# Convolve phase: bf16 row parts, bf16 transposes through half-size PSUM tiles, and a shorter row split

A Trainium2 kernel in raw Bass, reviewed for correctness before it was run.

## The reference

~~~python
import numpy as np
import jax
import jax.numpy as jnp
def _softmax(x, axis=-1):
    return jax.nn.softmax(x, axis=axis)
def _gelu(x):
    return jax.nn.gelu(x, approximate=True)
def _silu(x):
    return jax.nn.silu(x)
def _sigmoid(x):
    return jax.nn.sigmoid(x)
def _layernorm(x, axis=-1, eps=1e-05):
    m = jnp.mean(x, axis=axis, keepdims=True)
    v = jnp.var(x, axis=axis, keepdims=True)
    return (x - m) / jnp.sqrt(v + eps)
def _scatter_add(tgt, idx, src, axis=0):
    return tgt.at[idx].add(src)
def _segment_sum(src, seg, n):
    return jax.ops.segment_sum(src, seg, n)
kernel_name = 'mk_metaformer_d2_conv_nhwc256_r4_540b03'
def setup_inputs(seed: int=0):
    np.random.seed(seed)
    _w = jnp.asarray
    def _rec_inputs():
        import jax
        import jax.numpy as jnp
        _gk = jax.random.key(seed)
        x = -0.000125 + 0.9999 * jax.random.normal(jax.random.fold_in(_gk, 1), (8, 32, 32, 64), jnp.float32)
        return x
    x = _rec_inputs()
    def _L0_conv_setup():
        import jax, jax.numpy as jnp
        import numpy as np
        B, H, W, C = (8, 32, 32, 64)
        key = jax.random.key(seed)
        k1, k2 = jax.random.split(key)
        x = jax.random.normal(k1, (B, H, W, C), dtype=jnp.float32)
        gamma = jax.random.normal(k2, (), dtype=jnp.float32)
        return {'x': x, 'gamma': gamma}
    _L0_conv_all = _L0_conv_setup()
    _L0_conv_in = {k: v for k, v in _L0_conv_all.items() if k in ('gamma',)}
    del _L0_conv_all
    def _L0_ffn_setup():
        import jax, jax.numpy as jnp
        import numpy as np
        D_MODEL = 64
        N_EXPERTS = 16
        HIDDEN = 128
        SCALE = 0.02
        key = jax.random.key(seed)
        ks = jax.random.split(key, 5)
        x = jax.random.normal(ks[0], (4, 2048, D_MODEL), dtype=jnp.float32)
        gate_w = jax.random.normal(ks[1], (D_MODEL, N_EXPERTS), dtype=jnp.float32) * SCALE
        gate_b = jnp.zeros((N_EXPERTS,), dtype=jnp.float32)
        w1 = jax.random.normal(ks[2], (N_EXPERTS, D_MODEL, HIDDEN), dtype=jnp.float32) * SCALE
        w2 = jax.random.normal(ks[3], (N_EXPERTS, D_MODEL, HIDDEN), dtype=jnp.float32) * SCALE
        w3 = jax.random.normal(ks[4], (N_EXPERTS, HIDDEN, D_MODEL), dtype=jnp.float32) * SCALE
        return {'x': x, 'gate_w': gate_w, 'gate_b': gate_b, 'w1': w1, 'w2': w2, 'w3': w3}
    _L0_ffn_all = _L0_ffn_setup()
    _L0_ffn_in = {k: v for k, v in _L0_ffn_all.items() if k in ('gate_w', 'gate_b', 'w1', 'w2', 'w3')}
    del _L0_ffn_all
    def _L1_conv_setup():
        import jax, jax.numpy as jnp
        import numpy as np
        H_CONST = 1.0
        def binarize(w, H=H_CONST):
            return jnp.where(w >= 0, H, -H).astype(w.dtype)
        key = jax.random.key(seed)
        k1, k2 = jax.random.split(key)
        x = jax.random.normal(k1, (32, 56, 56, 64), dtype=jnp.float32)
        kernel = jax.random.normal(k2, (3, 3, 64, 64), dtype=jnp.float32) * 0.05
        return {'x': x, 'kernel': kernel}
    _L1_conv_all = _L1_conv_setup()
    _L1_conv_in = {k: v for k, v in _L1_conv_all.items() if k in ('kernel',)}
    del _L1_conv_all
    def _L1_ffn_setup():
        import jax, jax.numpy as jnp
        import numpy as np
        B, N, D = (16, 1024, 64)
        NUM_EXPERTS, TOP_K, HEADS = (4, 2, 4)
        N_EDGES = 262144
        LN_EPS = 1e-05
        def _layernorm(x, g, b):
            mu = x.mean(-1, keepdims=True)
            var = ((x - mu) ** 2).mean(-1, keepdims=True)
            return (x - mu) * jax.lax.rsqrt(var + LN_EPS) * g + b
        def _forward(x, edge_index, W_gat, att_src, att_dst, b_gat, ln_gamma, ln_beta, W1, b1, W2, b2):
            Bc, Nc, Dc = x.shape
            M = Bc * Nc
            x_flat = x.reshape(M, Dc)
            h = (x_flat @ W_gat).reshape(M, HEADS, NUM_EXPERTS)
            loops = jnp.arange(M, dtype=edge_index.dtype)
            src = jnp.concatenate([edge_index[0], loops])
            dst = jnp.concatenate([edge_index[1], loops])
            a_src = (h * att_src).sum(-1)
            a_dst = (h * att_dst).sum(-1)
            e = jax.nn.leaky_relu(a_src[src] + a_dst[dst], negative_slope=0.2)
            e_max = jax.ops.segment_max(e, dst, num_segments=M)
            ee = jnp.exp(e - e_max[dst])
            denom = jax.ops.segment_sum(ee, dst, num_segments=M)
            alpha = ee / (denom[dst] + 1e-16)
            msg = h[src] * alpha[:, :, None]
            agg = jax.ops.segment_sum(msg, dst, num_segments=M).reshape(M, HEADS * NUM_EXPERTS) + b_gat
            scores = _layernorm(agg, ln_gamma, ln_beta).reshape(M, HEADS, NUM_EXPERTS).mean(1)
            scores = scores.reshape(Bc, Nc, NUM_EXPERTS)
            topk_s, topk_i = jax.lax.top_k(scores, TOP_K)
            w = jax.nn.softmax(topk_s, axis=-1)
            out = jnp.zeros_like(x)
            for ei in range(NUM_EXPERTS):
                g = jnp.where(topk_i == ei, w, 0.0).sum(-1)
                hh = jax.nn.gelu(x @ W1[ei] + b1[ei], approximate=False)
                out = out + g[..., None] * (hh @ W2[ei] + b2[ei])
            return out
        key = jax.random.key(seed)
        ks = jax.random.split(key, 8)
        s = 0.05
        return {'x': jax.random.normal(ks[0], (B, N, D), jnp.float32), 'W_gat': jax.random.normal(ks[1], (D, HEADS * NUM_EXPERTS), jnp.float32) * s, 'att_src': jax.random.normal(ks[2], (HEADS, NUM_EXPERTS), jnp.float32) * s, 'att_dst': jax.random.normal(ks[3], (HEADS, NUM_EXPERTS), jnp.float32) * s, 'b_gat': jnp.zeros((HEADS * NUM_EXPERTS,), jnp.float32), 'ln_gamma': jnp.ones((HEADS * NUM_EXPERTS,), jnp.float32), 'ln_beta': jnp.zeros((HEADS * NUM_EXPERTS,), jnp.float32), 'W1': jax.random.normal(ks[4], (NUM_EXPERTS, D, 2 * D), jnp.float32) * s, 'b1': jnp.zeros((NUM_EXPERTS, 2 * D), jnp.float32), 'W2': jax.random.normal(ks[5], (NUM_EXPERTS, 2 * D, D), jnp.float32) * s, 'b2': jnp.zeros((NUM_EXPERTS, D), jnp.float32), 'edge_index': jax.random.randint(ks[6], (2, N_EDGES), 0, B * N, jnp.int32)}
    _L1_ffn_all = _L1_ffn_setup()
    _L1_ffn_in = {k: v for k, v in _L1_ffn_all.items() if k in ('W_gat', 'att_src', 'att_dst', 'b_gat', 'ln_gamma', 'ln_beta', 'W1', 'b1', 'W2', 'b2', 'edge_index')}
    del _L1_ffn_all
    return {'x': x, 'L0_conv_gamma': _L0_conv_in['gamma'], 'L0_ffn_gate_w': _L0_ffn_in['gate_w'], 'L0_ffn_gate_b': _L0_ffn_in['gate_b'], 'L0_ffn_w1': _L0_ffn_in['w1'], 'L0_ffn_w2': _L0_ffn_in['w2'], 'L0_ffn_w3': _L0_ffn_in['w3'], 'L1_conv_kernel': _L1_conv_in['kernel'], 'L1_ffn_W_gat': _L1_ffn_in['W_gat'], 'L1_ffn_att_src': _L1_ffn_in['att_src'], 'L1_ffn_att_dst': _L1_ffn_in['att_dst'], 'L1_ffn_b_gat': _L1_ffn_in['b_gat'], 'L1_ffn_ln_gamma': _L1_ffn_in['ln_gamma'], 'L1_ffn_ln_beta': _L1_ffn_in['ln_beta'], 'L1_ffn_W1': _L1_ffn_in['W1'], 'L1_ffn_b1': _L1_ffn_in['b1'], 'L1_ffn_W2': _L1_ffn_in['W2'], 'L1_ffn_b2': _L1_ffn_in['b2'], 'L1_ffn_edge_index': _L1_ffn_in['edge_index']}
def reference(x, L0_conv_gamma, L0_ffn_gate_w, L0_ffn_gate_b, L0_ffn_w1, L0_ffn_w2, L0_ffn_w3, L1_conv_kernel, L1_ffn_W_gat, L1_ffn_att_src, L1_ffn_att_dst, L1_ffn_b_gat, L1_ffn_ln_gamma, L1_ffn_ln_beta, L1_ffn_W1, L1_ffn_b1, L1_ffn_W2, L1_ffn_b2, L1_ffn_edge_index):
    import jax
    import jax.numpy as jnp
    def _L0_conv_ref(x, gamma):
        import jax, jax.numpy as jnp
        import numpy as np
        B, H, W, C = (8, 32, 32, 64)
        xp = jnp.transpose(x, (0, 3, 2, 1))
        b, c, w, h = xp.shape
        p = xp.reshape(b, c, w * h)
        q = jnp.swapaxes(p, 1, 2)
        s = jnp.einsum('bcn,bnd->bcd', p, q)
        m = jax.nn.softmax(s, axis=-1)
        n = jnp.einsum('bnc,bcd->bnd', q, m)
        n_new = jnp.swapaxes(n, 1, 2).reshape(b, c, w, h)
        out = gamma * n_new + xp
        return jnp.transpose(out, (0, 3, 2, 1))
    def _L0_ffn_ref(x, gate_w, gate_b, w1, w2, w3):
        import jax, jax.numpy as jnp
        import numpy as np
        D_MODEL = 64
        N_EXPERTS = 16
        HIDDEN = 128
        SCALE = 0.02
        n_experts = w1.shape[0]
        logits = jnp.einsum('bsd,de->bse', x, gate_w) + gate_b
        probs = jax.nn.softmax(logits, axis=-1)
        top_probs, top_idx = jax.lax.top_k(probs, 2)
        top_probs = top_probs / jnp.sum(top_probs, axis=-1, keepdims=True)
        dispatch = jnp.sum(jax.nn.one_hot(top_idx, n_experts, dtype=x.dtype) * top_probs[..., None], axis=-2)
        h1 = jnp.einsum('bsd,edh->bseh', x, w1)
        h2 = jnp.einsum('bsd,edh->bseh', x, w2)
        hidden = jax.nn.silu(h1) * h2
        expert_out = jnp.einsum('bseh,eho->bseo', hidden, w3)
        return jnp.einsum('bseo,bse->bso', expert_out, dispatch)
    def _L1_conv_ref(x, kernel):
        import jax, jax.numpy as jnp
        import numpy as np
        H_CONST = 1.0
        def binarize(w, H=H_CONST):
            return jnp.where(w >= 0, H, -H).astype(w.dtype)
        Wb = binarize(kernel)
        out = jax.lax.conv_general_dilated(x, Wb, window_strides=(1, 1), padding='SAME', dimension_numbers=('NHWC', 'HWIO', 'NHWC'))
        return out
    def _L1_ffn_ref(x, W_gat, att_src, att_dst, b_gat, ln_gamma, ln_beta, W1, b1, W2, b2, edge_index):
        import jax, jax.numpy as jnp
        import numpy as np
        B, N, D = (16, 1024, 64)
        NUM_EXPERTS, TOP_K, HEADS = (4, 2, 4)
        N_EDGES = 262144
        LN_EPS = 1e-05
        def _layernorm(x, g, b):
            mu = x.mean(-1, keepdims=True)
            var = ((x - mu) ** 2).mean(-1, keepdims=True)
            return (x - mu) * jax.lax.rsqrt(var + LN_EPS) * g + b
        def _forward(x, edge_index, W_gat, att_src, att_dst, b_gat, ln_gamma, ln_beta, W1, b1, W2, b2):
            Bc, Nc, Dc = x.shape
            M = Bc * Nc
            x_flat = x.reshape(M, Dc)
            h = (x_flat @ W_gat).reshape(M, HEADS, NUM_EXPERTS)
            loops = jnp.arange(M, dtype=edge_index.dtype)
            src = jnp.concatenate([edge_index[0], loops])
            dst = jnp.concatenate([edge_index[1], loops])
            a_src = (h * att_src).sum(-1)
            a_dst = (h * att_dst).sum(-1)
            e = jax.nn.leaky_relu(a_src[src] + a_dst[dst], negative_slope=0.2)
            e_max = jax.ops.segment_max(e, dst, num_segments=M)
            ee = jnp.exp(e - e_max[dst])
            denom = jax.ops.segment_sum(ee, dst, num_segments=M)
            alpha = ee / (denom[dst] + 1e-16)
            msg = h[src] * alpha[:, :, None]
            agg = jax.ops.segment_sum(msg, dst, num_segments=M).reshape(M, HEADS * NUM_EXPERTS) + b_gat
            scores = _layernorm(agg, ln_gamma, ln_beta).reshape(M, HEADS, NUM_EXPERTS).mean(1)
            scores = scores.reshape(Bc, Nc, NUM_EXPERTS)
            topk_s, topk_i = jax.lax.top_k(scores, TOP_K)
            w = jax.nn.softmax(topk_s, axis=-1)
            out = jnp.zeros_like(x)
            for ei in range(NUM_EXPERTS):
                g = jnp.where(topk_i == ei, w, 0.0).sum(-1)
                hh = jax.nn.gelu(x @ W1[ei] + b1[ei], approximate=False)
                out = out + g[..., None] * (hh @ W2[ei] + b2[ei])
            return out
        return _forward(x, edge_index, W_gat, att_src, att_dst, b_gat, ln_gamma, ln_beta, W1, b1, W2, b2)
    def _gn(v, G=32, eps=1e-05):
        B_, H_, W_, C_ = v.shape
        g = v.reshape(B_, H_, W_, G, C_ // G)
        m = jnp.mean(g, axis=(1, 2, 4), keepdims=True)
        s = jnp.var(g, axis=(1, 2, 4), keepdims=True)
        return ((g - m) / jnp.sqrt(s + eps)).reshape(v.shape)
    def _ln_c(v, eps=1e-06):
        m = jnp.mean(v, axis=-1, keepdims=True)
        s = jnp.var(v, axis=-1, keepdims=True)
        return (v - m) / jnp.sqrt(s + eps)
    def _ln_t(v, eps=1e-05):
        m = jnp.mean(v, axis=-1, keepdims=True)
        s = jnp.var(v, axis=-1, keepdims=True)
        return (v - m) / jnp.sqrt(s + eps)
    def _to_tokens(v):
        B_, H_, W_, C_ = v.shape
        return v.reshape(B_, H_ * W_, C_)
    def _from_tokens(t, like):
        return t.reshape(like.shape)
    x = x + _L0_conv_ref(_ln_c(x), L0_conv_gamma)
    t = _to_tokens(x)
    t = t + _L0_ffn_ref(_ln_t(t), L0_ffn_gate_w, L0_ffn_gate_b, L0_ffn_w1, L0_ffn_w2, L0_ffn_w3)
    x = _from_tokens(t, x)
    x = x + _L1_conv_ref(_ln_c(x), L1_conv_kernel)
    t = _to_tokens(x)
    t = t + _L1_ffn_ref(_ln_t(t), L1_ffn_W_gat, L1_ffn_att_src, L1_ffn_att_dst, L1_ffn_b_gat, L1_ffn_ln_gamma, L1_ffn_ln_beta, L1_ffn_W1, L1_ffn_b1, L1_ffn_W2, L1_ffn_b2, L1_ffn_edge_index)
    x = _from_tokens(t, x)
    return x
_drawn_inputs = setup_inputs
def setup_inputs(seed=0):
    import zlib
    import numpy as np
    out = dict(_drawn_inputs(seed))
    spreads = {'L0_ffn_gate_b': (0.0, 0.8),
     'L1_ffn_b_gat': (0.0, 0.8),
     'L1_ffn_ln_gamma': (1.0, 0.6),
     'L1_ffn_ln_beta': (0.0, 0.8),
     'L1_ffn_b1': (0.0, 0.8),
     'L1_ffn_b2': (0.0, 2.0)}
    factors = {'L0_ffn_gate_w': 8.0,
     'L0_ffn_w1': 8.0,
     'L0_ffn_w2': 8.0,
     'L0_ffn_w3': 8.0,
     'L1_ffn_W_gat': 8.0,
     'L1_ffn_att_src': 8.0,
     'L1_ffn_att_dst': 8.0,
     'L1_ffn_W1': 8.0,
     'L1_ffn_W2': 8.0}
    for name, (base, spread) in spreads.items():
        noise = np.random.default_rng([zlib.crc32(name.encode()), seed]).standard_normal(out[name].shape)
        drawn = base * np.exp(spread * noise) if base else spread * noise
        out[name] = jnp.asarray(drawn.astype(out[name].dtype))
    for name, factor in factors.items():
        out[name] = (out[name] * factor).astype(out[name].dtype)
    return out
~~~

## The kernel before

This version passed the check below.

Parts that the change does not touch are left out, as marked.

~~~python
from contextlib import ExitStack
import concourse.bass as bass
from concourse import mybir
F32 = mybir.dt.float32
BF16 = mybir.dt.bfloat16
I32 = mybir.dt.int32
U32 = mybir.dt.uint32
ALU = mybir.AluOpType
ACT = mybir.ActivationFunctionType
X = mybir.AxisListType.X
P = 128
B, HW_, C = 8, 1024, 64
N = B * HW_
T = N // P
E = 262144
EC = E // P
SRC_BITS = 13
KEY_ONE = 1 << 28
BEYOND = KEY_ONE | 0x7FF0 << SRC_BITS
FIELDS = 1 << 15
BLK = 64
ROW = 24
HEADS, NE = 4, 4
Q = HEADS * (NE + 1)
FAR = -3.0e38
NONE = -1.0e30
# ... lines 27 to 36 left out
class Arena:
    def __init__(self, nc, ctx, phase):
        self.nc, self.ctx, self.phase = nc, ctx, phase
        self.sems = []
    def sb(self, name, shape, dt=F32):
        return self.ctx.enter_context(self.nc.sbuf_tensor(f"{self.phase}_{name}", shape, dt))
    def ps(self, name, shape):
        return self.ctx.enter_context(self.nc.psum_tensor(f"{self.phase}_{name}", shape, F32))
    def sem(self, name):
        self.sems.append(self.nc.alloc_semaphore(f"{self.phase}_{name}"))
        return self.sems[-1]
def wait_apart(engine, sem, value, spare):
# ... lines 49 to 51 left out
    engine.wait_ge(sem, register)
def constants(nc, edge_index, ident, upper, p_sign, keys, x, x_sb, x_in):
    with ExitStack() as ctx:
        a = Arena(nc, ctx, "constants")
# ... lines 56 to 103 left out
class Sort:
    ROUND = 4 * P
    ROUNDS = EC // ROUND
    STAGES = range(12, 19)
    HALF = EC // 2
    HALF_ROUNDS = ROUNDS // 2
    SPLIT = 3
    WHOLE = 11 - SPLIT
    WANTS = 4 * len(STAGES)
# ... lines 113 to 190 left out
    def below(self, dve, m, part=None):
        self.exchange(dve, 10 - m, 1 - self.now(part), part)
    def turn_round(self, pe, banks, ident, stage, q, r):
        nth = self.HALF_ROUNDS * (4 * stage + q) + r
        if r == 0:
# ... lines 196 to 198 left out
        for t in range(4):
            at = (q % 2) * self.HALF + r * self.ROUND + t * P
            ins = pe.transpose(banks[nth % 2][:, t * P:(t + 1) * P], self.keys[0][:, at:at + P], ident[:, :])
        ins.then_inc(self.turned, 1)
    def copy_round(self, act, banks, stage, q, r):
        nth = self.HALF_ROUNDS * (4 * stage + q) + r
        at = (q % 2) * self.HALF + r * self.ROUND
        act.wait_ge(self.turned, nth + 1)
        act.activation(self.keys[1][:, at:at + self.ROUND], banks[nth % 2], ACT.Copy).then_inc(self.copied, 1)
    def due(self, tiles, units, first=14):
        whole = self.wanted_at(len(self.STAGES), 1)
# ... lines 210 to 215 left out
def gather(pool, to, rows, index, done, bound=None):
    where = bass.IndirectOffsetOnAxis(ap=index, axis=0)
    if bound is None:
        pool.indirect_dma_start(to, None, rows, where).then_inc(done, 16)
# ... lines 220 to 223 left out
class Norm:
    def __init__(self, a, name, groups, width, eps):
# ... lines 226 to 232 left out
        self.root_ready = a.sem(name + "_root_ready")
    def vector(self, dve, st, y, x, nth, y_ready, meanwhile=None):
        w = self.width
        st.link(dve.tensor_reduce(self.mean[:, :], x, X, ALU.add))
# ... lines 237 to 245 left out
        st.link(dve.reciprocal(self.rstd[:, :], self.root[:, :]))
        dve.tensor_tensor(y, y, per_channel(self.rstd[:, :], w), ALU.mult).then_inc(y_ready, 1)
        dve.wait_ge(y_ready, nth + 1)
    def scalar(self, act, nth):
        act.wait_ge(self.var_ready, nth + 1)
        act.activation(self.root[:, :], self.var[:, :], ACT.Sqrt).then_inc(self.root_ready, 1)
class LoopSteps:
    def __init__(self, engine, sem, i, per):
        self.engine, self.sem, self.i, self.per, self.n = engine, sem, i, per, 0
# ... lines 255 to 262 left out
        wait_apart(self.engine, self.sem, self.i * self.per + self.n, spare)
    def end(self):
        assert self.n == self.per, (self.n, self.per)
def top_two(dve, st, a, name, values, G, K):
    order = a.sb(name + "_order", [P, K])
    pick = a.sb(name + "_pick", [P, G, K])
    rest = a.sb(name + "_rest", [P, G, K])
    best = a.sb(name + "_best", [P, G])
    masks = [a.sb(name + f"_mask{n}", [P, G, K]) for n in range(2)]
    tops = [a.sb(name + f"_top{n}", [P, G]) for n in range(2)]
    rank = order[:, :].unsqueeze(1).to_broadcast([P, G, K])
    for k in range(K):
        st.mark(dve.memset(order[:, k:k + 1], float(K - k)))
    for n in range(2):
        now = values if n == 0 else rest[:, :, :]
        st.link(dve.tensor_reduce(tops[n][:, :], now, X, ALU.max))
        st.link(dve.tensor_tensor(pick[:, :, :], now, per_channel(tops[n][:, :], K), ALU.is_equal))
        st.link(dve.tensor_tensor(pick[:, :, :], pick[:, :, :], rank, ALU.mult))
        st.link(dve.tensor_reduce(best[:, :], pick[:, :, :], X, ALU.max))
        st.link(dve.tensor_tensor(masks[n][:, :, :], rank, per_channel(best[:, :], K), ALU.is_equal))
        if n == 0:
            st.link(dve.scalar_tensor_tensor(rest[:, :, :], masks[0][:, :, :], FAR, values, ALU.mult, ALU.add))
    return masks, tops
def two_weights(dve, st, a, name, out, tops, masks, gap, gap_exp, gap_ready, exp_ready, nth=0):
    G, K = out.shape[1], out.shape[2]
    w = [a.sb(name + f"_w{n}", [P, G]) for n in range(2)]
    dve.tensor_tensor(gap[:, :], tops[1][:, :], tops[0][:, :], ALU.subtract).then_inc(gap_ready, 1)
    dve.wait_ge(exp_ready, nth + 1)
    st.link(dve.tensor_scalar(w[1][:, :], gap_exp[:, :], 1.0, None, ALU.add))
    st.link(dve.reciprocal(w[0][:, :], w[1][:, :]))
    st.link(dve.tensor_tensor(w[1][:, :], w[0][:, :], gap_exp[:, :], ALU.mult))
    st.mark(dve.tensor_tensor(masks[0][:, :, :], masks[0][:, :, :], per_channel(w[0][:, :], K), ALU.mult))
    st.link(dve.tensor_tensor(masks[1][:, :, :], masks[1][:, :, :], per_channel(w[1][:, :], K), ALU.mult))
    st.link(dve.tensor_tensor(out, masks[0][:, :, :], masks[1][:, :, :], ALU.add))
TB = T // B
EARLY_TILES = 20
def split_rows(dve, st, y, rough, parts, ready):
    for n in (1, 0):
        st.link(dve.tensor_copy(rough[:, :, :], y[:, :, :]))
        st.mark(dve.tensor_copy(parts[:, :, n, :], rough[:, :, :]))
        st.link(dve.tensor_tensor(y[:, :, :], y[:, :, :], rough[:, :, :], ALU.subtract))
    dve.tensor_copy(parts[:, :, 2, :], y[:, :, :]).then_inc(ready, 1)
def split_weights(dve, st, w, remainder, same, cross):
    st.link(dve.tensor_copy(same[0], w))
    st.link(dve.tensor_copy(cross[C:2 * C], w[C:2 * C]))
    st.link(dve.tensor_tensor(remainder, w, same[0], ALU.subtract))
    st.link(dve.tensor_copy(same[1], remainder))
    st.link(dve.tensor_tensor(cross[0:C], remainder[0:C], same[1][0:C], ALU.subtract))
CAP = N + P
NTILES = 2 * T + 15
SPARE_ROWS = 16 * CAP
ROWX = 3 * C // 2 + 2
class Pick:
    def __init__(self, a, G, K):
        self.G, self.K = G, K
        self.order = a.sb("order", [P, K])
        self.pick = a.sb("pick", [P, G, K])
        self.rest = a.sb("rest", [P, G, K])
        self.best = a.sb("best", [P, G])
        self.masks = a.sb("masks", [P, 2, G, K])
        self.tops = a.sb("tops", [P, 2, G])
    def number(self, dve, st):
        for k in range(self.K):
            st.mark(dve.memset(self.order[:, k:k + 1], float(self.K - k)))
        dve.wait_ge(st.sem, st.n)
    def masks_of(self, dve, st, values):
        G, K = self.G, self.K
        rank = self.order[:, :].unsqueeze(1).to_broadcast([P, G, K])
        pick, best = self.pick[:, :, :], self.best[:, :]
        for n in range(2):
            now = values if n == 0 else self.rest[:, :, :]
            top, mask = self.tops[:, n, :], self.masks[:, n, :, :]
            st.link(dve.tensor_reduce(top, now, X, ALU.max))
            st.link(dve.tensor_tensor(pick, now, per_channel(top, K), ALU.is_equal))
            st.link(dve.tensor_tensor(pick, pick, rank, ALU.mult))
            st.link(dve.tensor_reduce(best, pick, X, ALU.max))
            st.link(dve.tensor_tensor(mask, rank, per_channel(best, K), ALU.is_equal))
            if n == 0:
                st.link(dve.scalar_tensor_tensor(self.rest[:, :, :], mask, FAR, values, ALU.mult, ALU.add))
class SplitWeights:
# ... lines 343 to 359 left out
    def cast_rough(self, act, m):
        w, (same0, same1, cross) = self.w[m], self.ws[m]
        if m == 0:
            act.wait_ge(self.loaded, 80)
        act.activation(same0[:, :], w[:, :], ACT.Copy)
        act.activation(cross[C:2 * C, :], w[C:2 * C, :], ACT.Copy).then_inc(self.cast, 1)
    def subtract_rough(self, dve, m):
        dve.wait_ge(self.cast, 2 * m + 1)
        dve.tensor_tensor(self.left[:, :], self.w[m][:, :], self.ws[m][0][:, :], ALU.subtract)\
            .then_inc(self.subtracted, 1)
    def cast_middle(self, act, m):
        act.wait_ge(self.subtracted, 2 * m + 1)
        act.activation(self.ws[m][1][:, :], self.left[:, :], ACT.Copy).then_inc(self.cast, 1)
    def subtract_middle(self, dve, m):
        dve.wait_ge(self.cast, 2 * m + 2)
        dve.tensor_tensor(self.ws[m][2][0:C, :], self.left[0:C, :], self.ws[m][1][0:C, :], ALU.subtract)\
            .then_inc(self.subtracted, 1)
def mixture(nc, gamma, gate_w, gate_b, x_sb, x_in, ident, upper, sort, weights, x_rows, y_rows, keys):
    K, H, ws, u3 = weights.K, weights.H, weights.ws, weights.u3
    XB, YB = 8, 4
    with ExitStack() as ctx:
# ... lines 381 to 394 left out
        gb = a.sb("gb", [P, K])
        ident16 = a.sb("ident16", [P, P], BF16)
        upper16 = a.sb("upper16", [P, P], BF16)
        ones16 = a.sb("ones16", [P, P], BF16)
# ... lines 399 to 433 left out
        yt = [a.sb(f"yt{n}", [P, C]) for n in range(YB)]
        banks = [a.ps(f"bank{n}", [P, 512]) for n in range(2)]
        turned = a.ps("turned", [P, 2, 512])
        banks45 = [a.ps(f"bank{n}", [P, 512]) for n in (4, 5)]
        banks67 = [a.ps(f"bank{n}", [P, 512]) for n in (6, 7)]
        gram, mix = banks[0], banks[1]
        row_turned = [v[:, :].bitcast(BF16) for v in banks45]
        logit_ps, rank_ps = banks67
        out_ps = [banks[0][:, 0:C], turned[:, 1, 0:C]]
        turn_banks = [banks[1][:, :], turned[:, 0, :]]
        maps_ps = turned[:, 1, :]
        h_ps = banks45
        xT_ps = [v[:, 0:P].bitcast(BF16) for v in banks67]
# ... lines 447 to 453 left out
        gate_steps = a.sem("gate_steps")
        y_ready = a.sem("y_ready")
        y_turned = a.sem("y_turned")
        aT_ready = a.sem("aT_ready")
# ... lines 458 to 491 left out
        STAGES = len(sort.STAGES)
# ... lines 493 to 498 left out
        def _(sp):
# ... lines 500 to 508 left out
            for e in range(K):
                first = sp.value_load(base_i[0:1, e:e + 1], min_val=0, max_val=SPARE_ROWS)
                sp.dma_start(x_rows[bass.ds(first, P), :], pad_row[:, :]).then_inc(pads_in, 16)
            for n in range(2):
                sp.wait_ge(scattered[n], 16 * 2 * TB * (B // 2))
            sp.wait_ge(pads_in, 16 * (K + 1))
            sp.wait_ge(maps_ready, 1)
            for j in range(NTILES):
                first = sp.value_load(maps[0:1, j:j + 1], min_val=0, max_val=SPARE_ROWS)
                if j >= XB:
                    sp.wait_ge(y_sent[j % XB], sent_count(y_sent, j - XB))
                sp.dma_start(xin[j % XB][:, :], x_rows[bass.ds(first, P), :]).then_inc(x_loaded[j % XB], 16)
            sp.wait_ge(sort.wanted, sort.WANTS + 1)
            sp.dma_start(keys[0:E].rearrange("(p c) -> p c", p=P), sort.keys[0][:, :]).then_inc(keys_stored, 16)
# ... lines 523 to 550 left out
        def _(dve):
# ... lines 552 to 571 left out
            def choose(g):
# ... lines 573 to 575 left out
                pick.masks_of(dve, gt, logits[:, :, :])
                dve.tensor_tensor(gap[:, :], pick.tops[:, 1, :], pick.tops[:, 0, :], ALU.subtract).then_inc(gap_ready, 1)
                dve.tensor_tensor(chosen[:, 0:TB, :], pick.masks[:, 0, :, :], pick.masks[:, 1, :, :], ALU.add)\
                    .then_inc(chosen_ready, 1)
# ... lines 580 to 703 left out
        def _(act):
            for b in range(B):
                n0.scalar(act, b)
                act.wait_ge(y_turned, b + 1)
                act.activation(aT[:, :].rearrange("c (n w) -> c n w", n=2), turned[0:C, :, :], ACT.Copy).then_inc(aT_ready, 1)
                if b > 0:
                    act.wait_ge(gap_ready, b)
# ... lines 711 to 715 left out
                for n in range(2):
                    act.wait_ge(rows_turned, 2 * b + n + 1)
                    act.activation(xs[:, n, :], row_turned[n], ACT.Copy).then_inc(xs_ready, 1)
                if b >= 2:
                    act.wait_ge(scattered[b % 2], 16 * 2 * TB * (b // 2))
# ... lines 721 to 728 left out
            def copy_x(j):
                act.wait_ge(x_turned, j + 1)
                act.activation(xT[j % 2][:, :], xT_ps[j % 2], ACT.Copy).then_inc(xT_ready, 1)
            def silu(j):
                act.wait_ge(h_ready, j + 1)
# ... lines 734 to 774 left out
        def _(pe):
            pe.wait_ge(consts_ready, 1)
            for b in range(B):
                pe.wait_ge(y_ready, b + 1)
                for t in range(TB):
                    ins = pe.matmul(gram[0:C, 0:C], y[:, t, :], y[:, t, :], start=(t == 0), stop=(t == TB - 1))
# ... lines 781 to 835 left out
            def combine(j):
# ... lines 837 to 839 left out
                pe.matmul(out_ps[j % 2], hidden[j % 2][:, :],
                          u3[:, :, :].rearrange("h e c -> h (e c)")[:, bass.ds(experts[j], C)], start=True, stop=True)\
                    .then_inc(out_ready, 1)
            made = 0
# ... lines 844 to 859 left out
            for s in range(STAGES):
                for q in range(4):
                    tiles_to(sort.due(NTILES, sort.wanted_at(s, q)))
                    for r in range(sort.HALF_ROUNDS):
                        sort.turn_round(pe, turn_banks, ident, s, q, r)
            tiles_to(NTILES)
            combine(NTILES - 1)
    return a.sems
class Starts:
# ... lines 869 to 909 left out
    def find_lanes(self, dve):
# ... lines 911 to 913 left out
        st.link(dve.tensor_scalar(self.upper_half[:, :], self.field[:, 0:1], float(P // 2), None, ALU.is_ge))
        st.link(dve.tensor_scalar(self.ahead[:, :], self.field[:, 0:1], float(P // 2), float(P // 2), ALU.max, ALU.subtract))
        st.link(dve.tensor_scalar(self.ahead[:, :], self.ahead[:, :], float(P), None, ALU.mult))
        st.link(dve.tensor_scalar(self.field[:, :], self.field[:, :], float(P // 2), float(P), ALU.min, ALU.mult))
# ... lines 918 to 931 left out
    def count_inside(self, dve):
# ... lines 933 to 939 left out
        st.mark(dve.tensor_scalar(self.at_f[:, :], self.at_f[:, :], float(E), None, ALU.min))
        st.link(dve.tensor_tensor(self.count[:, :], self.ends[:, 1:2], self.ends[:, 0:1], ALU.subtract))
        st.mark(dve.tensor_scalar(self.count_f[:, 0:1], self.count[:, :], float(P - 1), None, ALU.add))
        st.link(dve.tensor_scalar(self.count_f[:, 1:2], self.count[:, :], float(N - 1), None, ALU.add))
# ... lines 944 to 946 left out
        st.link(dve.tensor_copy(self.count_f[:, :], self.count_i[:, :]))
        st.link(dve.tensor_tensor(self.turns[:, :], self.count_f[:, 1:2], self.count_f[:, 0:1], ALU.subtract))
        st.link(dve.tensor_tensor(self.turns[:, :], self.turns[:, :], self.upper_half[:, :], ALU.mult))
        dve.tensor_tensor(self.turns[:, :], self.turns[:, :], self.count_f[:, 0:1], ALU.add).then_inc(self.turns_ready, 1)
    def turn(self, pe, bank, ident):
        pe.wait_ge(self.turns_ready, 1)
        pe.transpose(bank[0:1, 0:P], self.turns[:, :], ident[:, :]).then_inc(self.turns_turned, 1)
    def most_turns(self, dve, bank):
        st = self.st
        dve.wait_ge(self.turns_turned, 1)
        st.link(dve.tensor_reduce(self.most[:, :], bank[0:1, 0:P], X, ALU.max))
        st.link(dve.tensor_scalar(self.most[:, :], self.most[:, :], 1.0, None, ALU.max))
        st.link(dve.tensor_copy(self.turns_i[:, :], self.most[:, :]))
GROUPS = 4
GB = T // GROUPS
GC = GB * HEADS
TURN_STEPS = 104
class LastWeights:
    def __init__(self, a, W_gat, W1):
        self.W_gat, self.W1 = W_gat, W1
        self.K, self.H = W1.shape[0], W1.shape[2]
        F = HEADS * NE
        self.wg = a.sb("wg", [P, F])
        self.wgs = [a.sb(f"wg_part{n}", [P, F], BF16) for n in range(3)]
        self.u1 = a.sb("u1", [P, self.K * self.H])
        self.us = [a.sb(f"u1_part{n}", [P, self.K * self.H], BF16) for n in range(3)]
        self.left = a.sb("left", [P, self.K * self.H])
        self.loaded = a.sem("last_weights_in")
        self.parted = a.sem("last_weights_split")
    def load(self, sp):
        for half in range(2):
            sp.dma_start(self.wg[half * C:(half + 1) * C, :], self.W_gat).then_inc(self.loaded, 16)
            sp.dma_start(self.u1[half * C:(half + 1) * C, :].rearrange("c (e h) -> c e h", e=self.K),
                         self.W1.rearrange("e c h -> c e h")).then_inc(self.loaded, 16)
    def split(self, dve):
        dve.wait_ge(self.loaded, 64)
        st = Steps(dve, self.parted)
        for w, parts in ((self.wg, self.wgs), (self.u1, self.us)):
            split_weights(dve, st, w[:, :], self.left[:, 0:w.shape[1]], [parts[0][:, :], parts[1][:, :]], parts[2][:, :])
def convolve(nc, kernel_w, x_sb, stacks, ident, starts, last_weights, landing, y_rows, spent):
    S = 32
    PAD = S + 2
    with ExitStack() as ctx:
        a = Arena(nc, ctx, "convolve")
        starts.alloc(a)
        y = a.sb("y", [P, TB, C])
        parts = a.sb("parts", [P, TB, 3, C])
        y4 = a.sb("y4", [P, TB, C])
        parts4 = a.sb("parts4", [P, TB, 3, C])
        rough = a.sb("rough", [P, TB, C], BF16)
        padded = a.sb("padded", [P, 2, 3, PAD, S], BF16)
        cw = a.sb("cw", [P, 9 * C])
        signs = a.sb("signs", [P, 2, 9 * C], BF16)
        n2 = Norm(a, "n2", TB, C, 1e-6)
        n3 = Norm(a, "n3", TB, C, 1e-5)
        turned = [a.ps(f"turned{n}", [P, TB * P]) for n in range(2)]
        conv = a.ps("conv", [P, TB * C])
        turns_ps = a.ps("turns_ps", [P, 512])
        loaded = a.sem("weights_in")
        signed = a.sem("signs_ready")
        steps2 = a.sem("n2_steps")
        steps3 = a.sem("n3_steps")
        normed2 = a.sem("normed2")
        normed3 = a.sem("normed3")
        y_ready = a.sem("y_ready")
        y_turned = a.sem("y_turned")
        padded_ready = a.sem("padded_ready")
        conv_ready = a.sem("conv_ready")
        y4_ready = a.sem("y4_ready")
        y4_turned = a.sem("y4_turned")
        y4_copied = a.sem("y4_copied")
        outs_in = [a.sem(f"outs_in{b}") for b in range(B)]
        outs_added = a.sem("outs_added")
        block = ctx.enter_context(nc.Block())
        @block.gpsimd
        def _(pool):
            nc.clear_and_free_semaphores(spent)
            starts.gather(pool)
        @block.sync
        def _(sp):
            for b in range(B):
                for c in range(2):
                    rows = y_rows[c * N + b * TB * P:c * N + (b + 1) * TB * P, :].rearrange("(t p) c -> p t c", p=P)
                    sp.dma_start(landing[:, b * TB:(b + 1) * TB, c, :], rows).then_inc(outs_in[b], 16)
            for half in range(2):
                sp.dma_start(cw[half * C:(half + 1) * C, :].rearrange("c (a d) -> c a d", d=C),
                             kernel_w.rearrange("a b c d -> c (a b) d")).then_inc(loaded, 16)
            last_weights.load(sp)
            starts.load(sp)
        @block.vector
        def _(dve):
            dve.sem_inc(y4_copied, 2)
            dve.sem_inc(y4_turned, 2)
            dve.wait_ge(loaded, 32)
            st = Steps(dve, signed)
            st.link(dve.tensor_scalar(cw[:, :], cw[:, :], 0.0, None, ALU.is_ge))
            st.mark(dve.tensor_scalar(signs[:, 0, :], cw[:, :], 2.0, -1.0, ALU.mult, ALU.add))
            st.mark(dve.tensor_scalar(signs[C:P, 1, :], cw[C:P, :], 2.0, -1.0, ALU.mult, ALU.add))
            st.mark(dve.memset(signs[0:C, 1, :], 0.0))
            st.link(dve.memset(padded[:, :, :, :, :], 0.0))
            spare = dve.alloc_register(f"dve_spare_{a.phase}"), signed, 5
            def before(b):
                st = LoopSteps(dve, steps2, b, 12)
                n2.vector(dve, st, y[:, :, :], x_sb[:, bass.ds(b * TB, TB), :], b, normed2)
                split_rows(dve, st, y, rough, parts, y_ready)
                st.end()
            def behind(b):
                st = LoopSteps(dve, steps3, b, 13)
                xb = x_sb[:, bass.ds(b * TB, TB), :]
                dve.wait_ge(conv_ready, b + 1)
                st.link_apart(dve.tensor_tensor(xb, xb, conv[:, :].rearrange("p (t c) -> p t c", t=TB), ALU.add), spare)
                n3.vector(dve, st, y4[:, :, :], xb, b, normed3)
                dve.wait_ge(y4_turned, 2 * b + 2)
                split_rows(dve, st, y4, rough, parts4, y4_ready)
                st.end()
            def image(b):
                dve.wait_ge(y_turned, 2 * b + 2)
                before(b + 1)
                dve.wait_ge(y_ready, b + 2)
                behind(b)
            st = Steps(dve, outs_added)
            def add_outs(b):
                tiles = slice(b * TB, (b + 1) * TB)
                dve.wait_ge(outs_in[b], 32)
                for c in range(2):
                    st.link(dve.tensor_tensor(x_sb[:, tiles, :], x_sb[:, tiles, :], landing[:, tiles, c, :], ALU.add))
            add_outs(0)
            before(0)
            for b in range(1, B):
                add_outs(b)
            with dve.Fori(0, B // 2) as b:
                image(b)
            starts.find_lanes(dve)
            with dve.Fori(B // 2, B - 1) as b:
                image(b)
            dve.wait_ge(y_ready, B)
            behind(B - 1)
            last_weights.split(dve)
            starts.count_inside(dve)
            starts.most_turns(dve, turns_ps)
        @block.scalar
        def _(act):
            act.wait_ge(signed, 5)
            def pad(b, first):
                if not first:
                    act.wait_ge(conv_ready, b)
                for n in range(2):
                    if n == 1 and not first:
                        n3.scalar(act, b - 1)
                    act.wait_ge(y_turned, 2 * b + n + 1)
                    image = turned[n][:, :].rearrange("c (r w) -> c r w", w=S)
                    for w in range(3):
                        left, right = max(1 - w, 0), min(S, S + 1 - w)
                        act.activation(padded[:, n, w, 1:S + 1, left:right], image[:, :, left + w - 1:right + w - 1],
                                       ACT.Copy).then_inc(padded_ready, 1)
            def stack(b):
                for n in range(2):
                    act.wait_ge(y4_turned, 2 * b + n + 3)
                    act.activation(stacks[n][:, bass.ds(b * TB * P, TB * P)], turned[n][:, :], ACT.Copy)\
                        .then_inc(y4_copied, 1)
            n2.scalar(act, 0)
            pad(0, True)
            with act.Fori(0, B - 1) as b:
                n2.scalar(act, b + 1)
                pad(b + 1, False)
                stack(b)
            n3.scalar(act, B - 1)
            stack(B - 1)
        @block.tensor
        def _(pe):
            pe.wait_ge(signed, 5)
            spare = pe.alloc_register(f"pe_spare_{a.phase}"), signed, 5
            def turn(source, ready, b, free, free_at, done):
                wait_apart(pe, ready, b + 1, spare)
                for n in range(2):
                    for t in range(TB):
                        if t == 0:
                            wait_apart(pe, free, free_at + n, spare)
                        stacked = source[:, t, n:n + 2, :].rearrange("p n c -> p (n c)")
                        ins = pe.transpose(turned[n][:, t * P:(t + 1) * P], stacked, ident[:, :])
                    ins.then_inc(done, 1)
            def convolution(b):
                wait_apart(pe, padded_ready, 6 * b + 6, spare)
                for t in range(TB):
                    for n in range(2):
                        for tap in range(9):
                            r, w = 4 * t + tap // 3, tap % 3
                            ins = pe.matmul(conv[:, t * C:(t + 1) * C], padded[:, n, w, r:r + 4, :],
                                            signs[:, n, tap * C:(tap + 1) * C],
                                            start=(n == 0 and tap == 0), stop=(n == 1 and tap == 8))
                ins.then_inc(conv_ready, 1)
            turn(parts, y_ready, 0, y4_copied, 1, y_turned)
            with pe.Fori(0, B - 1) as b:
                convolution(b)
                turn(parts, y_ready, b + 1, y4_copied, 2 * b + 1, y_turned)
                wait_apart(pe, padded_ready, 6 * b + 12, spare)
                turn(parts4, y4_ready, b, y4_copied, 2 * b + 1, y4_turned)
            convolution(B - 1)
            turn(parts4, y4_ready, B - 1, y4_copied, 2 * B - 1, y4_turned)
            starts.turn(pe, turns_ps, ident)
def publish(nc, last_weights, att_src, att_dst, b1, W2, b2, stacks, eo, ident, rows, ad_sb, table, edge_sums, edge_tops):
    K, H, wgs, us = last_weights.K, last_weights.H, last_weights.wgs, last_weights.us
    F = HEADS * NE
    G = 4 * P
    GROUPS = N // G
    LAG = 2
    with ExitStack() as ctx:
        a = Arena(nc, ctx, "publish")
        att = a.sb("att", [P, 2, F])
        ub1 = a.sb("ub1", [H, K])
        u2 = a.sb("u2", [H, K, C])
        ub2 = a.sb("ub2", [P, K * C])
        h_sb = a.sb("h_sb", [P, T, F])
        products = a.sb("products", [P, 2, T, F])
        as_sb = a.sb("as_sb", [P, T, HEADS])
        hidden = a.sb("hidden", [H, K, G])
        sums = a.sb("sums", [P, 2, G])
        own = a.sb("own", [P, T, HEADS])
        feats = a.ps("feats", [P, 2, 512])
        h1 = a.ps("h1", [H, 2, G])
        acc = a.ps("acc", [P, 2, G])
        back = a.ps("back", [P, 4, K * C])
        loaded = a.sem("weights_in")
        feats_ready = a.sem("feats_ready")
# ... lines 1171 to 1181 left out
        def _(dve):
# ... lines 1183 to 1203 left out
            nd.link(dve.scalar_tensor_tensor(edge_tops[:, :, :], own[:, :, :], 0.2, own[:, :, :], ALU.mult, ALU.max))
            spare = dve.alloc_register(f"dve_spare_{a.phase}"), loaded, 80
            def add_bias(g):
                wait_apart(dve, back_ready, g + 2, spare)
                dve.tensor_tensor(eo[:, bass.ds(g * 4, 4), :], back[:, :, :],
                                  ub2[:, :].unsqueeze(1).to_broadcast([P, 4, K * C]), ALU.add).then_inc(added, 1)
            with dve.Fori(0, GROUPS) as g:
                add_bias(g)
        @block.tensor
        def _(pe):
            for t in range(T):
                for n in range(3):
                    ins = pe.matmul(feats[:, t // 32, (t % 32) * F:(t % 32 + 1) * F],
                                    stacks[n // 2][:, t * P:(t + 1) * P], wgs[n][:, :], start=(n == 0), stop=(n == 2))
            ins.then_inc(feats_ready, 1)
            pe.wait_ge(loaded, 80)
            spare = pe.alloc_register(f"pe_spare_{a.phase}"), loaded, 80
            def out_product(n, e):
                wait_apart(pe, h1_read, n + 3, spare)
# ... lines 1223 to 1225 left out
            def turn_back(g):
                wait_apart(pe, acc_read, g + 2, spare)
                pe.wait_ge(added, g + 1)
                for q in range(4):
                    for pair in range(2):
                        ins = pe.transpose(back[:, q, pair * P:(pair + 1) * P], sums[:, pair, q * P:(q + 1) * P],
                                           ident[:, :])
                ins.then_inc(back_ready, 1)
            def group(g, first):
                tokens = [s[:, bass.ds(g * G, G)] for s in stacks]
                for e in range(K):
                    n = g * K + e
# ... lines 1238 to 1255 left out
        def _(act):
            act.wait_ge(loaded, 80)
            def copy_sums(g):
                act.wait_ge(back_ready, g + 1)
                act.wait_ge(hidden_read, g * K + K + 4)
                act.activation(sums[:, :, :], acc[:, :, :], ACT.Copy).then_inc(acc_read, 1)
            def group(g, first):
                for e in range(K):
# ... lines 1264 to 1284 left out
def edges(nc, keys_dram, table, starts, ident, ad_sb, sums, tops, times):
    with ExitStack() as ctx:
# ... lines 1287 to 1378 left out
        LAST = GROUPS - 1
        def tiles(g):
            return slice(g * GB, (g + 1) * GB)
        def split(dve, st, parts, value, rest, ready):
            st.link(dve.tensor_copy(parts[:, 0, :], value))
            st.link(dve.tensor_tensor(rest, value, parts[:, 0, :], ALU.subtract))
            st.link(dve.tensor_copy(parts[:, 1, :], rest))
            st.link(dve.tensor_tensor(rest, rest, parts[:, 1, :], ALU.subtract))
            dve.tensor_copy(parts[:, 2, :], rest).then_inc(ready, 1)
        @block.gpsimd
        def _(pool):
# ... lines 1390 to 1408 left out
        def _(dve):
# ... lines 1410 to 1429 left out
            keys_i = keys_ps[:, 0:P].bitcast(I32)
            def place_sources(st, part, ready):
                st.link(dve.tensor_scalar(src[:, part], keys_i[:, part], N - 1, None, ALU.bitwise_and))
                dve.sem_inc(ready, 1)
# ... lines 1434 to 1468 left out
            with dve.Fori(0, turns) as k:
# ... lines 1470 to 1476 left out
                for g in range(GROUPS):
# ... lines 1478 to 1508 left out
                    st.link(dve.tensor_tensor(now[:, :], found[:, :, :].rearrange("p t h -> p (t h)"), old, ALU.max))
                    dve.tensor_tensor(fall[:, :], old, now[:, :], ALU.subtract).then_inc(fall_ready, 1)
                    split(dve, st, now_parts, now[:, :], left2[:, :], now_parts_ready)
                    dve.wait_ge(fall_ready, at(g))
# ... lines 1513 to 1558 left out
        def _(pe):
# ... lines 1560 to 1562 left out
            def turn_keys(nth):
                wait_apart(pe, keys_in, nth * 16 + 16, spare)
                pe.transpose(keys_ps[:, 0:P], krow[:, :], ident[:, :]).then_inc(keys_turned, 1)
            def turn_hot(nth, g):
                wait_apart(pe, hot_ready, nth + 1, spare)
# ... lines 1568 to 1597 left out
            with pe.Fori(0, turns) as k:
                for g in range(GROUPS):
# ... lines 1600 to 1602 left out
                    wait_apart(pe, score_ready, nth + 1, spare)
                    pe.transpose(score_ps, score[:, :, :].rearrange("p t h -> p (t h)"), ident[:, :]).then_inc(score_turned, 1)
                    wait_apart(pe, ends_ready, nth + 1, spare)
                    pe.transpose(end_ps, ends[:, :], ident[0:GC, 0:GC]).then_inc(ends_turned, 1)
                    wait_apart(pe, end_parts_ready, nth + 1, spare)
                    for t in range(GB):
# ... lines 1609 to 1631 left out
def route(nc, b_gat, ln_gamma, ln_beta, table, edge_sums, edge_tops, times, ad_sb, x_sb, eo, out_dram):
    F = HEADS * NE
    PARTS = 4
    TP = T // PARTS
    with ExitStack() as ctx:
# ... lines 1637 to 1667 left out
        def _(dve):
# ... lines 1669 to 1672 left out
            for n in range(PARTS):
# ... lines 1674 to 1680 left out
                gaps_marks.append(st.n)
                dve.tensor_tensor(gap[:, 1, :, :], shared[:, :, :], top[:, :, :], ALU.subtract).then_inc(gaps_ready, 1)
                dve.wait_ge(exps_ready, n + 1)
                def by_head(v):
# ... lines 1685 to 1734 left out
def build(nc, x, gamma, gate_w, gate_b, w1, w2, w3, kernel_w, W_gat, att_src, att_dst, b_gat, ln_gamma, ln_beta,
          W1, b1, W2, b2, edge_index, out):
    keys_dram = nc.dram_tensor("keys_dram", (E + P,), F32).ap()
    table = nc.dram_tensor("table", (N, ROW), F32).ap()
    x_rows = nc.dram_tensor("x_rows", (SPARE_ROWS + P, ROWX), F32).ap()
    y_rows = nc.dram_tensor("y_rows", (2 * N, C), F32).ap()
# ... lines 1741 to 1770 left out
_INS = ["x", "L0_conv_gamma", "L0_ffn_gate_w", "L0_ffn_gate_b", "L0_ffn_w1", "L0_ffn_w2", "L0_ffn_w3",
        "L1_conv_kernel", "L1_ffn_W_gat", "L1_ffn_att_src", "L1_ffn_att_dst", "L1_ffn_b_gat", "L1_ffn_ln_gamma",
        "L1_ffn_ln_beta", "L1_ffn_W1", "L1_ffn_b1", "L1_ffn_W2", "L1_ffn_b2", "L1_ffn_edge_index"]
_OUTS = [((B, 32, 32, C), "float32")]
def kernel(**inputs):
# ... lines 1776 to 1781 left out
    for name in _INS:
        a = _np.ascontiguousarray(inputs[name])
        arrays[f"in_{name}_dram"] = a
        args.append(nc.dram_tensor(f"in_{name}_dram", a.shape, _mybir.dt.from_np(a.dtype), kind="ExternalInput").ap())
    for i, (shape, dtype) in enumerate(_OUTS):
        dt = _mybir.dt.from_np(_np.dtype(dtype))
        args.append(nc.dram_tensor(f"out_{i}_dram", shape, dt, kind="ExternalOutput").ap())
# ... lines 1789 to 1793 left out
~~~

## The change

The convolution phase splits each normalised row into three bf16 parts and transposes them on the TensorEngine. The change stores the parts directly as bf16, so `split_rows` loses its `rough` buffer and one copy per part. The transposes then run in bf16 against a bf16 identity. Each `turned` tile shrinks from two PSUM banks to one and is read through a bf16 bitcast. Step counts and the start-up semaphore value are adjusted to match.

~~~diff
--- before.py
+++ after.py
@@ -295,13 +295,12 @@
     st.link(dve.tensor_tensor(masks[1][:, :, :], masks[1][:, :, :], per_channel(w[1][:, :], K), ALU.mult))
     st.link(dve.tensor_tensor(out, masks[0][:, :, :], masks[1][:, :, :], ALU.add))
 TB = T // B
 EARLY_TILES = 20
-def split_rows(dve, st, y, rough, parts, ready):
+def split_rows(dve, st, y, parts, ready):
     for n in (1, 0):
-        st.link(dve.tensor_copy(rough[:, :, :], y[:, :, :]))
-        st.mark(dve.tensor_copy(parts[:, :, n, :], rough[:, :, :]))
-        st.link(dve.tensor_tensor(y[:, :, :], y[:, :, :], rough[:, :, :], ALU.subtract))
+        st.link(dve.tensor_copy(parts[:, :, n, :], y[:, :, :]))
+        st.link(dve.tensor_tensor(y[:, :, :], y[:, :, :], parts[:, :, n, :], ALU.subtract))
     dve.tensor_copy(parts[:, :, 2, :], y[:, :, :]).then_inc(ready, 1)
 def split_weights(dve, st, w, remainder, same, cross):
     st.link(dve.tensor_copy(same[0], w))
     st.link(dve.tensor_copy(cross[C:2 * C], w[C:2 * C]))
@@ -989,18 +988,18 @@
     with ExitStack() as ctx:
         a = Arena(nc, ctx, "convolve")
         starts.alloc(a)
         y = a.sb("y", [P, TB, C])
-        parts = a.sb("parts", [P, TB, 3, C])
+        parts = a.sb("parts", [P, TB, 3, C], BF16)
         y4 = a.sb("y4", [P, TB, C])
-        parts4 = a.sb("parts4", [P, TB, 3, C])
-        rough = a.sb("rough", [P, TB, C], BF16)
+        parts4 = a.sb("parts4", [P, TB, 3, C], BF16)
+        ident16 = a.sb("ident16", [P, P], BF16)
         padded = a.sb("padded", [P, 2, 3, PAD, S], BF16)
         cw = a.sb("cw", [P, 9 * C])
         signs = a.sb("signs", [P, 2, 9 * C], BF16)
         n2 = Norm(a, "n2", TB, C, 1e-6)
         n3 = Norm(a, "n3", TB, C, 1e-5)
-        turned = [a.ps(f"turned{n}", [P, TB * P]) for n in range(2)]
+        turned = [a.ps(f"turned{n}", [P, TB * P // 2]) for n in range(2)]
         conv = a.ps("conv", [P, TB * C])
         turns_ps = a.ps("turns_ps", [P, 512])
         loaded = a.sem("weights_in")
         signed = a.sem("signs_ready")
@@ -1042,23 +1041,24 @@
             st.link(dve.tensor_scalar(cw[:, :], cw[:, :], 0.0, None, ALU.is_ge))
             st.mark(dve.tensor_scalar(signs[:, 0, :], cw[:, :], 2.0, -1.0, ALU.mult, ALU.add))
             st.mark(dve.tensor_scalar(signs[C:P, 1, :], cw[C:P, :], 2.0, -1.0, ALU.mult, ALU.add))
             st.mark(dve.memset(signs[0:C, 1, :], 0.0))
+            st.mark(dve.tensor_copy(ident16[:, :], ident[:, :]))
             st.link(dve.memset(padded[:, :, :, :, :], 0.0))
-            spare = dve.alloc_register(f"dve_spare_{a.phase}"), signed, 5
+            spare = dve.alloc_register(f"dve_spare_{a.phase}"), signed, 6
             def before(b):
-                st = LoopSteps(dve, steps2, b, 12)
+                st = LoopSteps(dve, steps2, b, 10)
                 n2.vector(dve, st, y[:, :, :], x_sb[:, bass.ds(b * TB, TB), :], b, normed2)
-                split_rows(dve, st, y, rough, parts, y_ready)
+                split_rows(dve, st, y, parts, y_ready)
                 st.end()
             def behind(b):
-                st = LoopSteps(dve, steps3, b, 13)
+                st = LoopSteps(dve, steps3, b, 11)
                 xb = x_sb[:, bass.ds(b * TB, TB), :]
                 dve.wait_ge(conv_ready, b + 1)
                 st.link_apart(dve.tensor_tensor(xb, xb, conv[:, :].rearrange("p (t c) -> p t c", t=TB), ALU.add), spare)
                 n3.vector(dve, st, y4[:, :, :], xb, b, normed3)
                 dve.wait_ge(y4_turned, 2 * b + 2)
-                split_rows(dve, st, y4, rough, parts4, y4_ready)
+                split_rows(dve, st, y4, parts4, y4_ready)
                 st.end()
             def image(b):
                 dve.wait_ge(y_turned, 2 * b + 2)
                 before(b + 1)
@@ -1085,25 +1085,25 @@
             starts.count_inside(dve)
             starts.most_turns(dve, turns_ps)
         @block.scalar
         def _(act):
-            act.wait_ge(signed, 5)
+            act.wait_ge(signed, 6)
             def pad(b, first):
                 if not first:
                     act.wait_ge(conv_ready, b)
                 for n in range(2):
                     if n == 1 and not first:
                         n3.scalar(act, b - 1)
                     act.wait_ge(y_turned, 2 * b + n + 1)
-                    image = turned[n][:, :].rearrange("c (r w) -> c r w", w=S)
+                    image = turned[n][:, :].bitcast(BF16).rearrange("c (r w) -> c r w", w=S)
                     for w in range(3):
                         left, right = max(1 - w, 0), min(S, S + 1 - w)
                         act.activation(padded[:, n, w, 1:S + 1, left:right], image[:, :, left + w - 1:right + w - 1],
                                        ACT.Copy).then_inc(padded_ready, 1)
             def stack(b):
                 for n in range(2):
                     act.wait_ge(y4_turned, 2 * b + n + 3)
-                    act.activation(stacks[n][:, bass.ds(b * TB * P, TB * P)], turned[n][:, :], ACT.Copy)\
+                    act.activation(stacks[n][:, bass.ds(b * TB * P, TB * P)], turned[n][:, :].bitcast(BF16), ACT.Copy)\
                         .then_inc(y4_copied, 1)
             n2.scalar(act, 0)
             pad(0, True)
             with act.Fori(0, B - 1) as b:
@@ -1113,18 +1113,18 @@
             n3.scalar(act, B - 1)
             stack(B - 1)
         @block.tensor
         def _(pe):
-            pe.wait_ge(signed, 5)
-            spare = pe.alloc_register(f"pe_spare_{a.phase}"), signed, 5
+            pe.wait_ge(signed, 6)
+            spare = pe.alloc_register(f"pe_spare_{a.phase}"), signed, 6
             def turn(source, ready, b, free, free_at, done):
                 wait_apart(pe, ready, b + 1, spare)
                 for n in range(2):
                     for t in range(TB):
                         if t == 0:
                             wait_apart(pe, free, free_at + n, spare)
                         stacked = source[:, t, n:n + 2, :].rearrange("p n c -> p (n c)")
-                        ins = pe.transpose(turned[n][:, t * P:(t + 1) * P], stacked, ident[:, :])
+                        ins = pe.transpose(turned[n][:, :].bitcast(BF16)[:, t * P:(t + 1) * P], stacked, ident16[:, :])
                     ins.then_inc(done, 1)
             def convolution(b):
                 wait_apart(pe, padded_ready, 6 * b + 6, spare)
                 for t in range(TB):
~~~

## The check

The check is the build for the chip, then a run in the instruction-level simulator with its race detector on. The run must end, and the outputs must be finite and agree with the reference within bounds. The ways it can end:

A. it passes
B. a data race: two accesses to the same memory (SBUF, PSUM or DRAM) that nothing orders, a PSUM bank conflict among them
C. a semaphore race: a wait that different increments can meet, or an increment or clear that is not ordered with a wait and can change what the wait sees
D. deadlock or hang: instructions wait on each other for ever, whether the build finds the cycle, the simulator stops, or the run times out
E. NaN or inf turns up in an output or on the way
F. wrong values: finite, but they differ from the reference by more than the check allows
G. a read of memory that was never written or still holds another tile's data, or an access out of bounds
H. the build refuses the kernel: no space, an operand or instruction that the hardware rules do not allow, or a check of the builder such as low-precision accumulation
I. the chip stops the program with an error

## The review, before the run

**Start-up semaphore `signed`.** The DVE issues one link, three marks, the new mark `dve.tensor_copy(ident16[:, :], ident[:, :])`, and a closing link on the memset of `padded`. That is six increments. The scalar wait, the tensor wait and both `spare` tuples all moved from 5 to 6. PE therefore cannot read `ident16`, and ACT cannot write `padded`, before all six have landed. `ident` comes from an earlier phase, and this phase's PE code already relied on it.

**Step counts.** `split_rows` previously took three steps per part and now takes two, over two parts. That is two fewer per call: 12 to 10 in `before` and 13 to 11 in `behind`. `LoopSteps.end` asserts equality, and both totals agree. The number of links, and so of waits on register values, is unchanged; only the marks went.

**`parts` and `parts4`, DVE against PE.** The copy into `parts[:, :, n, :]` is linked before the subtraction reads it, and the subtraction is linked before the next copy reads `y`. PE waits on `y_ready`, raised by the last copy, which the DVE issues after the earlier links were met. All three parts are therefore ordered.
- Reuse of `parts`: `dve.wait_ge(y_turned, 2 * b + 2)` precedes `before(b + 1)`.
- Reuse of `parts4`: `dve.wait_ge(y4_turned, 2 * b + 2)`, with a preset of 2, means turn b-1 is complete.
- Overwriting `y4` in `behind(b + 1)`: `conv_ready >= b + 2` comes from a PE convolution issued after PE waited on `y4_ready >= b + 1`.

Nothing depended on `rough` for ordering.

**PSUM `turned`, PE against ACT.** `TB * P // 2` is 512 fp32 words, exactly one bank, and the bitcast gives 1024 bf16 columns. Eight transposes of 128 columns fill it with no unwritten column. The phase now uses two `turned` banks, one `conv` bank and one `turns_ps` bank, four of eight. No tile shares a bank, so ACT reading `turned[0]` while PE fills `turned[1]` is safe.
- `turn(parts, ..., b + 1)` waits for `y4_copied` of 2b+1+n. With the preset of 2, that is stack b-1, part n, done.
- The pad of image b is covered by `padded_ready` of 6b+6 in `convolution(b)`.
- `turn(parts4, ..., b)` waits for 6b+12, which is six increments per pad.
- The last turn asks for 2B-1 and 2B, which stack B-2 provides.

**Transpose rules.** Input, identity and output are all bf16. Unit step, 128 columns and starts at multiples of 256 bytes keep every pair an aligned word, as the Trainium skill's PSUM page requires for 2-byte transposes. The mixture phase already bitcasts whole banks to bf16 as `row_turned`. Clearing written bits in these banks cannot hurt `conv`, which has its own bank.

**Odd bf16 reads.** For w = 2, ACT reads `image[:, :, 1:32]`, which starts 2 bytes past a word boundary. The PSUM page allows a bf16 read at any element-aligned address on ScalarE. The 4-byte rule concerns writes, and here the write goes to SBUF. This is the only new access form.

**Numerics.** Rounding y to bf16 and subtracting the rounded value is the same arithmetic as through `rough`. The fp32 parts held bf16 values, and transposing bf16 against ones and zeros is exact. Subtraction still writes fp32. `padded` is bf16, and `stacks` feeds matmuls beside bf16 weights, so the copies lose nothing.

**Space.** Two parts buffers drop from 6 KiB to 3 KiB per partition. The 1 KiB `rough` goes, and `ident16` adds 256 bytes.

**Least trusted place.** `split_rows` changed its signature. Both convolve calls were updated, but much of the mixture's vector code is not shown. A call there in the old form would fail at build. The mixture stores packed bf16 rows (`ROWX = 3 * C // 2 + 2`), which the old fp32-parts helper did not suit, so a call is unlikely. The odd PSUM read comes second.

Chances: A 0.89, B 0.02, C 0.01, D 0.01, E 0.01, F 0.02, G 0.01, H 0.03, I 0.00.

Forecast: A

## The result

The version passed the check. It also gave the right result on a Trainium2 chip.

## Which parts matter

Each of these was run through the same check:

- the change without its part at lines 1089 to 1089 (from `act.wait_ge(signed, 5)`) of the kernel before: passed the check
- the change without its part at lines 1117 to 1126 (from `pe.wait_ge(signed, 5)`) of the kernel before: was refused by the build ("AssertionError: matmul: lhsT has dtype dt.bfloat16 and rhs dt.float32; when either input is float32 or float32r both must have the same dtype (the compiler back end fails NEFF generation with NCC_IBIR034 "Mixing of 32-bit and non-32-bit Matmult inputs not supported"); tensor_copy one operand into a tile of the other's dtype /   line 1766, in build: convolve(nc, kernel_w, x_sb, stacks, ident, starts, last_weights, /   line 1115, in convolve: @block.tensor")

## Why

The version passed the check and was right on a Trainium2 chip.

**Row split.** In `split_rows` the rounded part goes straight into `parts[:, :, n, :]` through `st.link`, and the subtraction reads that slice. The lines of `link` and `mark` are left out. From their use, a link makes the DVE wait for that step. The copy is therefore finished before the subtraction reads it, and the subtraction before the next copy reads `y`. Marking the copy instead would have left a same-engine read after write with no wait (not run).

**Step counts.** Each part gives two steps instead of three, over two parts. The totals fall from 12 to 10 in `before` and from 13 to 11 in `behind`. `assert self.n == self.per, (self.n, self.per)` would have stopped the build on a stale total (not run).

**Start-up.** Six DVE increments now reach `signed`: one link, four marks and the closing link on the memset of `padded`. With the ACT wait left at 5 the kernel still passed, so that edit does not carry the result.

The code offers a reason. ACT's first write to `padded` follows `act.wait_ge(y_turned, 2 * b + n + 1)`. PE raises `y_turned` only after it waits on `y_ready`. The DVE raises `y_ready` in `before(0)`, after the link on the memset. The same chain orders PE's first read of `ident16`, since `turn` waits on `y_ready` first. PE's wait at 5 alone was not run.

**Transpose operands.** The parts are now bf16, so the identity must be too. With the PE part left out, the build refused the kernel: "lhsT has dtype dt.bfloat16 and rhs dt.float32". That part bundles the wait, the spare tuple, the output bitcast and `ident16`. The message pins only the operand pair.

**PSUM tiles.** `TB * P // 2` is 512 fp32 words, or 1024 bf16 columns after the bitcast. Eight transposes of 128 columns fill them exactly, in unit steps from even starts. Keeping the fp32 view in `pad` or `stack` would have offered 512 columns, each a pair of bf16 values, where 1024 are needed (not run).

**Reuse of `turned`.** With the preset of 2, `y4_copied` reaches 2b+2 after stack b-1. `turn(parts, y_ready, b + 1, y4_copied, 2 * b + 1, y_turned)` asks for 2b+1 and 2b+2. Pad b is closed by `6 * b + 6` in `convolution`, and pad b+1 by `6 * b + 12` before the second turn. The counts are unchanged. Each `turned` tile is one bank of its own, so ACT on one and PE on the other do not meet.

**Numerics.** For the first two parts split off, the old code rounded to bf16 in `rough`, copied that to fp32 and subtracted `rough`. The new code subtracts the same rounded value. The last part was an fp32 remainder that ACT's copy into the bf16 `padded` rounded; it is now rounded at its own copy. A transpose moves bf16 values without changing them, so what `padded` and `stacks` receive should be the same.

**Not settled.** No run isolates the `spare` tuples, the split or the tile size. The lines of `wait_apart` after its signature are mostly left out, so what a spare value of 5 would do is open.

## On a chip

The result already includes a right answer on a Trainium2 chip, so correctness there is not left to the simulator for these inputs. The access form that the review calls new, a bf16 ScalarE read of PSUM starting 2 bytes past a word, is measured as exact in the Trainium skill's page "PSUM — Partial Sum Buffer". Nothing shown gives the speed.

## The review in hindsight

The forecast was right. The steps it rested on were the recounts: six increments on `signed`, two fewer steps per `split_rows` call, and 1024 bf16 columns in one bank. The check that input, identity and output are all bf16 also mattered. The run without the PE part shows the builder refuses a bf16 and fp32 pair.

One step holds as written but a run shows that part of it was not needed. The review said "PE therefore cannot read `ident16`, and ACT cannot write `padded`, before all six have landed", resting both on the raised waits. The ACT wait left at 5 passed as well. For ACT the order already comes from the chain `y_ready`, `y_turned`, whose semaphores the review named elsewhere without following ACT's wait on `y_turned`. It did not change the forecast, but a reader could take the 6 on the ACT side as essential.

The least trusted place, a leftover call with the old `split_rows` signature, is closed by the build having passed.

## What to carry to other kernels

When a buffer changes to bf16, follow it to every matmul or transpose it feeds: the builder refuses a bf16 operand beside an fp32 one, the identity included. When a start-up step is added, recount the increments, then ask whether a later wait already gives the order. Here the run with the ACT wait at its old value passed. When a PSUM tile is halved and bitcast, count the columns written against its bytes; for 2-byte transposes, check unit step and even, word-aligned runs.
